# A change to a kernel

A Trainium2 kernel in Tile for eight cores. Each change is traced through the code before it is run; then its result is given, and at the end why.

## The inputs

From the reference program:

~~~python
kernel_name = 'mk_cond_resid_d2_seqx_r2_c152d2'
~~~

The reference program's inputs, by name, type and shape, before any split over the cores:

~~~text
x: bfloat16 [4, 1024, 1024]
fside_BxSx1_0: bfloat16 [4, 1024, 1]
cond_2048: bfloat16 [4, 1024]
L1_cond_W_emb: bfloat16 [1024, 2048]
L1_cond_b_emb: bfloat16 [2048]
L1_cond_g_norm: bfloat16 [1024]
L1_cond_W_qkv: bfloat16 [1024, 3072]
L1_cond_g_q: bfloat16 [64]
L1_cond_g_k: bfloat16 [64]
L1_cond_W_out: bfloat16 [1024, 1024]
~~~

## The kernel

This version passes the check below.

~~~python
import numpy as np
import concourse.bass as bass
import concourse.tile as tile
from concourse import mybir
from concourse.libnrt import (
    PhysicalAddress,
    get_dma_mask_from_physical,
    logical_to_physical_core_id,
)
from concourse.masks import make_identity
F32 = mybir.dt.float32
BF16 = mybir.dt.bfloat16
AF = mybir.ActivationFunctionType
ALU = mybir.AluOpType
AX = mybir.AxisListType
P = 128
K_TOP = 10240
SAMPLE_TARGET = 2340
GRID_S = [0.5 / 4096, 0.72 / 4096, 0.88 / 4096, 1.04 / 4096, 1.3 / 4096, 1.8 / 4096]
GRID_E = [0.84, 0.89, 0.925, 0.96, 1.0]
GRID_2 = [0.994, 0.997, 1.0, 1.003, 1.006]
GRID_3 = [0.9988, 0.9994, 1.0, 1.0006, 1.0012]
PAIR = ("core_a", "core_b")
ALL = ("core_a", "core_b", "hbm")
def input_shard_spec():
    return {
        "x": (PAIR, None, None),
        "fside_BxSx1_0": (PAIR, None, None),
        "L1_cond_W_emb": (None, ALL),
        "L1_cond_b_emb": (ALL,),
    }
def _peer(arm, rank):
    lg = arm.logical - arm.logical % 8 + rank
    phys = logical_to_physical_core_id(lg, arm.pa.node_id, trn_type="TRN2")
    pa = PhysicalAddress.from_phys(phys, arm.pa.node_id)
    return pa, get_dma_mask_from_physical(arm.pa.phys, phys)
def kernel(tc, ins, outs):
    nc = tc.nc
    from contextlib import ExitStack
    with ExitStack() as es:
        _body(es, tc, nc, ins, outs[0])
def _body(es, tc, nc, ins, out):
    x, fs, cond = ins["x"], ins["fside_BxSx1_0"], ins["cond_2048"]
    w_emb, b_emb = ins["L1_cond_W_emb"], ins["L1_cond_b_emb"]
    w_qkv, w_out = ins["L1_cond_W_qkv"], ins["L1_cond_W_out"]
    g_norm, g_q, g_k = ins["L1_cond_g_norm"], ins["L1_cond_g_q"], ins["L1_cond_g_k"]
    cst = es.enter_context(tc.sbuf_pool(name="cst", bufs=1))
    wts = es.enter_context(tc.sbuf_pool(name="wts", bufs=1))
    big = es.enter_context(tc.sbuf_pool(name="big", bufs=1))
    sm = es.enter_context(tc.sbuf_pool(name="sm", bufs=4))
    al = es.enter_context(tc.sbuf_pool(name="al", bufs=1))
    wk = es.enter_context(tc.sbuf_pool(name="wk", bufs=2))
    pmm = es.enter_context(tc.psum_pool(name="pmm", bufs=2))
    pss = es.enter_context(tc.psum_pool(name="pss", bufs=5))
    pso = es.enter_context(tc.psum_pool(name="pso", bufs=1))
    dram = es.enter_context(tc.tile_pool(name="dram", bufs=1, space=bass.MemoryType.DRAM))
    pid = nc.partition_id()
    batch = pid // 2
    half = pid % 2
    nc.scalar.preload_act_table_set("natural_log_exp_and_others")
    ident = cst.tile([P, P], BF16, name="ident")
    make_identity(nc, ident[:])
    ident_f = cst.tile([P, P], F32, name="ident_f")
    make_identity(nc, ident_f[:])
    ones_f = cst.tile([P, P], F32, name="ones_f")
    nc.gpsimd.memset(ones_f[:], 1.0)
    half_f = cst.tile([P, P], F32, name="half_f")
    nc.gpsimd.memset(half_f[:], 0.5)
    bones = cst.tile([P, P], BF16, name="bones")
    nc.gpsimd.memset(bones[:], 0.0)
    nc.gpsimd.memset(bones[0:64, 0:64], 1.0)
    nc.gpsimd.memset(bones[64:128, 64:128], 1.0)
    eps = cst.tile([P, 1], F32, name="eps")
    nc.gpsimd.memset(eps[:], 1e-6)
    neg = cst.tile([P, P], F32, name="neg")
    nc.gpsimd.memset(neg[:], -3.0e38)
    own0 = half * 512
    oth0 = 512 - half * 512
    xt = big.tile([P, 4, 1024], BF16, name="xt")
    st = cst.tile([P, 4], BF16, name="st")
    trow = cst.tile([P, 1024], BF16, name="trow")
    for r in range(4):
        nc.sync.dma_start(out=xt[:, r, :], in_=x[0, bass.ds(own0 + r * P, P), :])
        if r == 0:
            nc.scalar.dma_start(out=trow[:], in_=cond[bass.ds(batch, 1), :].to_broadcast([P, 1024]))
    nc.scalar.dma_start(out=st[:], in_=fs[0, bass.ds(own0, 512), :].rearrange("(r p) o -> p (r o)", p=P))
    wemb_t = al.tile([P, 8, 256], BF16, name="wemb_t", offset=40960)
    cond_t = cst.tile([4, 1024], BF16, name="cond_t")
    nc.scalar.dma_start(out=cond_t[:], in_=cond[:, :])
    nc.scalar.dma_start(out=wemb_t[:], in_=w_emb.rearrange("(k p) n -> p k n", p=P))
    bemb_t = cst.tile([4, 256], BF16, name="bemb_t")
    nc.scalar.dma_start(out=bemb_t[:], in_=b_emb.rearrange("(o n) -> o n", o=1).to_broadcast([4, 256]))
    eye4 = nc.inline_tensor(np.eye(4, dtype=np.float32), name="eye4")
    bsel = cst.tile([4, 1], F32, name="bsel")
    nc.scalar.dma_start(out=bsel[:], in_=eye4[bass.ds(batch, 1), :].rearrange("o b -> b o"))
    gn = cst.tile([P, 8], BF16, name="gn")
    nc.scalar.dma_start(out=gn[:], in_=g_norm.rearrange("(k p) -> p k", p=P))
    gqk = cst.tile([P, 2], BF16, name="gqk")
    for j, g in enumerate((g_q, g_k)):
        for i in range(2):
            nc.scalar.dma_start(out=gqk[64 * i : 64 * i + 64, j : j + 1], in_=g.rearrange("(p o) -> p o", o=1))
    consts = nc.inline_tensor(np.tile(np.concatenate([np.array(GRID_S + GRID_E + GRID_2 + GRID_3, dtype=np.float32), np.arange(1, 9, dtype=np.float32)]), (P, 1)), name="consts")
    gr = cst.tile([P, len(GRID_S) + len(GRID_E) + len(GRID_2) + len(GRID_3) + 8], F32, name="gr")
    nc.scalar.dma_start(out=gr[:], in_=consts[:, :])
    wqkv_t = wts.tile([P, 8, 3072], BF16, name="wqkv_t")
    wv = w_qkv.rearrange("(k p) n -> p k n", p=P)
    for part in (1, 2, 0):
        nc.sync.dma_start(out=wqkv_t[:, :, part * 1024 : part * 1024 + 1024], in_=wv[:, :, part * 1024 : part * 1024 + 1024])
    wout_t = wts.tile([P, 8, 1024], BF16, name="wout_t")
    nc.sync.dma_start(out=wout_t[:], in_=w_out.rearrange("(k p) n -> p k n", p=P))
    gg = cst.tile([P, 1], F32, name="gg")
    nc.vector.tensor_scalar(gg[:], gqk[:, 0:1], gqk[:, 1:2], None, ALU.mult)
    nc.vector.tensor_scalar(gg[:], gg[:], 0.125, None, ALU.mult)
    ss_mine = cst.tile([4, 256], F32, name="ss_mine")
    ss_all = cst.tile([4, 8, 256], F32, name="ss_all")
    samp = cst.tile([P, 2, 128], F32, name="samp")
    cand = cst.tile([P, 2, 132], F32, name="cand")
    k_peer = big.tile([P, 8, 512], BF16, name="k_peer")
    v_own = big.tile([P, 4, 16, 65], BF16, name="v_own")
    v_peer = big.tile([P, 4, 16, 65], BF16, name="v_peer")
    recv = dram.tile([7, 512, 1024], BF16, name="recv")
    nc.gpsimd.memset(v_own[:, :, :, 64:65], 1.0)
    cc = es.enter_context(
        tc.collective(
            replica_groups=[list(range(8))],
            shared_outs=[ss_all[:], samp[:, 1, :], cand[:, 1, :], k_peer[:], v_peer[:], recv[:]],
            sems=6,
        )
    )
    s_ss, s_k, s_v, s_o, s_smp, s_cand = cc.sems
    def swap(dst, src, sem):
        for arm in tc.SwitchCoreId([mybir.EngineType.Pool], n=128):
            pa, mask = _peer(arm, (arm.logical % 8) ^ 1)
            cc.remote_dma(dst, src, remote_sem=sem, pid=pa.pnc, routing_id=pa.rid, dma_engine_mask=mask)
            cc.wait_inc(sem, mask.bit_count(), acquire=[dst])
    v = al.tile([P, 4, 1024], F32, name="v", offset=0)
    exs = [al.tile([P, 1024], F32, name=f"ex{i}", offset=16384 + 4096 * i) for i in range(2)]
    sqs = [al.tile([P, 1024], BF16, name=f"sq{i}", offset=40960 + 2048 * i) for i in range(2)]
    ws = [al.tile([P, 1024], F32, name=f"w{i}", offset=24576 + 4096 * i) for i in range(3)]
    junk_a = al.tile([P, 1024], BF16, name="junk_a", offset=36864)
    junk_v = al.tile([P, 256], F32, name="junk_v", offset=38912)
    def gate_values(xr, sr, vr, base, ex):
        m1 = wk.tile([P, 512], BF16, name="m1", bufs=1)
        nc.vector.tensor_max(m1[:], xr[:, 0:512], xr[:, 512:1024])
        m2 = wk.tile([P, 256], BF16, name="m2", bufs=1)
        nc.vector.tensor_max(m2[:], m1[:, 0:256], m1[:, 256:512])
        m3 = wk.tile([P, 128], BF16, name="m3", bufs=1)
        nc.vector.tensor_max(m3[:], m2[:, 0:128], m2[:, 128:256])
        nmx = sm.tile([P, 1], F32, name="nmx")
        nc.vector.tensor_reduce(nmx[:], m3[:], AX.X, ALU.max, negate=True)
        ssum = sm.tile([P, 1], F32, name="ssum")
        nc.scalar.activation(ex[:], xr, AF.Exp, bias=nmx[:], accum_out=ssum[:])
        ci = sm.tile([P, 1], F32, name="ci")
        nc.vector.reciprocal(ci[:], ssum[:])
        nc.vector.tensor_scalar(ci[:], ci[:], sr, 1.0 / 32.0, ALU.mult, ALU.mult)
        nc.vector.scalar_tensor_tensor(vr, ex[:], ci[:], trow[:], ALU.mult, ALU.mult)
        nc.vector.copy_predicated(vr[:, bass.ds(base, P)], ident_f[:].bitcast(mybir.dt.uint32), neg[:])
    for r in range(4):
        gate_values(xt[:, r, :], st[:, r : r + 1], v[:, r, :], own0 + r * P, exs[r % 2])
        for j in range(4):
            c0 = 256 * r + 64 * j
            nc.vector.max(samp[:, 0, (4 * r + j) * 8 : (4 * r + j) * 8 + 8], v[:, r, c0 : c0 + 64])
    swap(samp[:, 1, :], samp[:, 0, :], s_smp)
    def count_grid(data, tg, n, nd):
        cnt = sm.tile([P, 8], F32, name="cnt")
        ntg = sm.tile([P, 8], F32, name="ntg")
        nc.vector.tensor_scalar(ntg[:, nd:n], tg[:, nd:n], -1.0, None, ALU.mult)
        for g in range(n):
            if g < nd:
                nc.vector.tensor_scalar(junk_v[:].rearrange("p (a b) -> p a b", a=2), data, tg[:, g : g + 1], None, ALU.is_ge, ALU.add, accum_out=cnt[:, g : g + 1])
            else:
                nc.scalar.activation(junk_a[:, 0:256].rearrange("p (a b) -> p a b", a=2), data, AF.Sign, bias=ntg[:, g : g + 1], accum_out=cnt[:, g : g + 1])
        nc.vector.tensor_scalar(cnt[:, nd:n], cnt[:, nd:n], 0.5, 128.0, ALU.mult, ALU.add)
        c_ps = pmm.tile([P, 8], F32, tag="mm", name="c_ps")
        nc.tensor.matmul(c_ps[:, 0:n], lhsT=ones_f[:], rhs=cnt[:, 0:n], start=True, stop=True)
        return c_ps
    def interp(tg, c_ps, n, target, sub):
        num = sm.tile([P, 8], F32, name="num")
        nc.vector.tensor_scalar(num[:, 0:n], c_ps[:, 0:n], target, sub, ALU.subtract, ALU.add)
        den = sm.tile([P, 8], F32, name="den")
        nc.vector.tensor_sub(den[:, 0 : n - 1], num[:, 0 : n - 1], num[:, 1:n])
        nc.vector.tensor_scalar(den[:, 0 : n - 1], den[:, 0 : n - 1], 1.0, None, ALU.max)
        nc.vector.reciprocal(den[:, 0 : n - 1], den[:, 0 : n - 1])
        nc.vector.tensor_mul(num[:, 0 : n - 1], num[:, 0 : n - 1], den[:, 0 : n - 1])
        nc.vector.tensor_scalar(num[:, 0 : n - 1], num[:, 0 : n - 1], 0.0, 1.0, ALU.max, ALU.min)
        dt_ = sm.tile([P, 8], F32, name="dt_")
        nc.vector.tensor_sub(dt_[:, 0 : n - 1], tg[:, 1:n], tg[:, 0 : n - 1])
        acc = sm.tile([P, 1], F32, name="acc")
        nc.vector.scalar_tensor_tensor(den[:, 0 : n - 1], num[:, 0 : n - 1], 1.0, dt_[:, 0 : n - 1], ALU.mult, ALU.mult, accum_out=acc[:])
        t = sm.tile([P, 1], F32, name="t")
        nc.vector.tensor_add(t[:], acc[:], tg[:, 0:1])
        return t
    def grid(base, off, n):
        tg = sm.tile([P, 8], F32, name="tg")
        nc.vector.tensor_scalar(tg[:, 0:n], gr[:, off : off + n], base[:], None, ALU.mult)
        return tg
    et_ps = pmm.tile([P, 8, 4], BF16, tag="mm", name="et_ps")
    for k in range(8):
        nc.tensor.transpose(et_ps[:, k, :], cond_t[:, k * P : k * P + P], ident[0:4, 0:4])
    embT = cst.tile([P, 8, 4], BF16, name="embT")
    nc.vector.tensor_copy(embT[:], et_ps[:])
    ss_ps = pmm.tile([4, 256], F32, tag="mm", name="ss_ps")
    for k in range(8):
        nc.tensor.matmul(ss_ps[:], lhsT=embT[:, k, :], rhs=wemb_t[:, k, :], start=k == 0, stop=k == 7)
    nc.vector.tensor_add(ss_mine[:], ss_ps[:], bemb_t[:])
    inc = cc.remote_dma_broadcast_einops(ss_all[:], ss_mine[:], remote_sem=s_ss, repeat="R p f -> S p R f")
    cc.wait_inc(s_ss, inc, acquire=[ss_all[:]])
    sst_ps = pmm.tile([P, 16], F32, tag="mm", name="sst_ps")
    for j in range(16):
        nc.tensor.matmul(sst_ps[:, j : j + 1], lhsT=ss_all[:, j // 2, (j % 2) * P : (j % 2) * P + P], rhs=bsel[:], start=True, stop=True)
    a_t = cst.tile([P, 8], F32, name="a_t")
    b_t = cst.tile([P, 8], F32, name="b_t")
    nc.vector.scalar_tensor_tensor(a_t[:], sst_ps[:, 0:8], 1.0, gn[:], ALU.add, ALU.mult)
    nc.vector.tensor_copy(b_t[:], sst_ps[:, 8:16])
    sv = samp[:].rearrange("p a (s e) -> p a s e", e=8)
    sg = sm.tile([P, 1], F32, name="sg")
    nc.vector.tensor_reduce(sg[:], sv[:, :, :, 0], AX.XY, ALU.add)
    t0_ps = pmm.tile([P, 1], F32, tag="mm", name="t0_ps")
    nc.tensor.matmul(t0_ps[:], lhsT=ones_f[:], rhs=sg[:], start=True, stop=True)
    n = len(GRID_S)
    tg = grid(t0_ps, 0, n)
    t_hi = interp(tg, count_grid(samp[:], tg, n, 4), n, float(SAMPLE_TARGET), 0.0)
    nt_hi = sm.tile([P, 1], F32, name="nt_hi")
    nc.vector.tensor_scalar(nt_hi[:], t_hi[:], -1.0, None, ALU.mult)
    for i, r in enumerate((3, 0, 1, 2)):
        w = ws[i % 3]
        if r == 3:
            w = ws[2]
            nc.gpsimd.tensor_scalar(w[:], v[:, r, :], t_hi[:], None, ALU.is_lt)
            nc.gpsimd.tensor_mul(w[:], w[:], v[:, r, :])
        else:
            w = ws[r % 2]
            nc.vector.scalar_tensor_tensor(w[:], v[:, r, :], t_hi[:], v[:, r, :], ALU.is_lt, ALU.mult)
        nc.scalar.activation(junk_a[:], v[:, r, :], AF.Sign, bias=nt_hi[:], accum_out=cand[:, 0, 128 + r : 129 + r])
        if r != 3:
            for j in range(4):
                nc.vector.max(cand[:, 0, (4 * r + j) * 8 : (4 * r + j) * 8 + 8], w[:, 256 * j : 256 * j + 256])
    for j in range(4):
        nc.vector.max(cand[:, 0, (12 + j) * 8 : (12 + j) * 8 + 8], ws[2][:, 256 * j : 256 * j + 256])
    swap(cand[:, 1, :], cand[:, 0, :], s_cand)
    sg2 = sm.tile([P, 1], F32, name="sg2")
    nc.vector.tensor_reduce(sg2[:], cand[:, :, 128:132], AX.XY, ALU.add)
    m_ps = pmm.tile([P, 1], F32, tag="mm", name="m_ps")
    nc.tensor.matmul(m_ps[:], lhsT=half_f[:], rhs=sg2[:], start=True, stop=True)
    rank = sm.tile([P, 1], F32, name="rank")
    nc.vector.tensor_scalar(rank[:], m_ps[:], -1.0, float(K_TOP - 524288), ALU.mult, ALU.add)
    E = cand[:, :, 0:128]
    off = len(GRID_S)
    t_e = t_hi
    for gi, gd in enumerate((GRID_E, GRID_2, GRID_3)):
        n = len(gd)
        tg = grid(t_e, off, n)
        off += n
        t_e = interp(tg, count_grid(E, tg, n, 3), n, rank[:], 4.5 if gi == 2 else 0.0)
    c2 = sm.tile([P, 1], F32, name="c2")
    w2 = wk.tile([P, 2, 128], F32, name="w2", bufs=1)
    nc.vector.tensor_scalar(w2[:], E, t_e[:], None, ALU.is_ge, ALU.add, accum_out=c2[:])
    c2_ps = pmm.tile([P, 1], F32, tag="mm", name="c2_ps")
    nc.tensor.matmul(c2_ps[:], lhsT=ones_f[:], rhs=c2[:], start=True, stop=True)
    nc.vector.scalar_tensor_tensor(w2[:], E, t_e[:], E, ALU.is_lt, ALU.mult)
    top = sm.tile([P, 8], F32, name="top")
    nc.vector.max(top[:], w2[:].rearrange("p a b -> p (a b)"))
    f_ps = pss.tile([P, 3, P], F32, tag="s", name="f_ps")
    for j in range(3):
        nc.tensor.matmul(f_ps[:, j, :], lhsT=top[:, j : j + 1].to_broadcast([P, P]), rhs=ident_f[:], start=True, stop=True)
    srt = sm.tile([P, 8], F32, name="srt")
    nc.vector.max(srt[:], f_ps[:].rearrange("p a b -> p (a b)"))
    mm = sm.tile([P, 1], F32, name="mm")
    nc.vector.tensor_sub(mm[:], rank[:], c2_ps[:])
    sel = sm.tile([P, 8], F32, name="sel")
    thr = cst.tile([P, 1], F32, name="thr")
    nc.vector.scalar_tensor_tensor(sel[:], gr[:, off : off + 8], mm[:], srt[:], ALU.is_equal, ALU.mult, accum_out=thr[:])
    chk = sm.tile([P, 2], F32, name="chk")
    nc.vector.tensor_scalar(w2[:], E, thr[:], None, ALU.is_ge, ALU.add, accum_out=chk[:, 0:1])
    j16 = sm.tile([P, 2, 16], F32, name="j16")
    cv = E.rearrange("p a (s e) -> p a s e", e=8)
    nc.vector.tensor_scalar(j16[:], cv[:, :, :, 7], thr[:], None, ALU.is_ge, ALU.add, accum_out=chk[:, 1:2])
    k_ps = pmm.tile([P, 2], F32, tag="mm", name="k_ps")
    nc.tensor.matmul(k_ps[:], lhsT=ones_f[:], rhs=chk[:], start=True, stop=True)
    bad = sm.tile([P, 3], F32, name="bad")
    nc.vector.tensor_scalar(bad[:, 0:1], k_ps[:, 0:1], rank[:], None, ALU.not_equal)
    nc.vector.tensor_scalar(bad[:, 1:2], thr[:], 0.0, None, ALU.is_le)
    nc.vector.tensor_copy(bad[:, 2:3], k_ps[:, 1:2])
    badi = cst.tile([P, 1], mybir.dt.int32, name="badi")
    bads = sm.tile([P, 1], F32, name="bads")
    nc.vector.tensor_reduce(bads[:], bad[:], AX.X, ALU.add)
    nc.vector.tensor_copy(badi[:], bads[:])
    xp = big.tile([P, 4, 1024], F32, name="xp")
    xn = big.tile([P, 4, 1024], BF16, name="xn")
    xnT = al.tile([P, 8, 512], BF16, name="xnT", offset=16384)
    k_own = al.tile([P, 8, 512], BF16, name="k_own", offset=0)
    qT = al.tile([P, 8, 512], BF16, name="qT", offset=8192)
    def norm_rows():
        for r in range(4):
            nc.vector.scalar_tensor_tensor(xp[:, r, :], v[:, r, :], thr[:], xt[:, r, :], ALU.is_ge, ALU.add)
            sq = sqs[r % 2]
            ms = sm.tile([P, 1], F32, name="ms")
            nc.scalar.activation(sq[:], xp[:, r, :], AF.Square, accum_out=ms[:])
            rs = sm.tile([P, 1], F32, name="rs")
            nc.scalar.activation(rs[:], ms[:], AF.Ln, bias=eps[:], scale=1.0 / 1024)
            nc.scalar.activation(rs[:], rs[:], AF.Exp, scale=-0.5)
            nc.vector.tensor_scalar(xn[:, r, :], xp[:, r, :], rs[:], None, ALU.mult)
    norm_rows()
    flag = nc.values_load(badi[0:1, 0:1], min_val=0, max_val=1 << 24)
    with tc.If(flag != 0):
        vp = al.tile([P, 4, 1024], F32, name="vp", offset=24576)
        sp_ = sm.tile([P, 4], BF16, name="sp_")
        nc.sync.dma_start(out=sp_[:], in_=fs[0, bass.ds(oth0, 512), :].rearrange("(r p) o -> p (r o)", p=P))
        for r in range(4):
            xq = sqs[0]
            nc.sync.dma_start(out=xq[:], in_=x[0, bass.ds(oth0 + r * P, P), :])
            gate_values(xq[:], sp_[:, r : r + 1], vp[:, r, :], oth0 + r * P, exs[0])
        mx = sm.tile([P, 2], F32, name="mx")
        nc.vector.tensor_reduce(mx[:, 0:1], trow[:], AX.X, ALU.max, apply_absolute_value=True)
        sa = sm.tile([P, 8], F32, name="sa")
        nc.vector.tensor_copy(sa[:, 0:4], st[:])
        nc.vector.tensor_copy(sa[:, 4:8], sp_[:])
        nc.vector.tensor_reduce(mx[:, 1:2], sa[:], AX.X, ALU.max, apply_absolute_value=True)
        b_ps = pmm.tile([P, 1], F32, tag="mm", name="b_ps")
        nc.tensor.matmul(b_ps[:], lhsT=ones_f[:], rhs=mx[:, 1:2], start=True, stop=True)
        hi = cst.tile([P, 1], F32, name="hi")
        nc.vector.tensor_scalar(hi[:], b_ps[:], mx[:, 0:1], None, ALU.mult)
        nc.vector.tensor_scalar(thr[:], hi[:], -1.0, None, ALU.mult)
        with tc.For_i(0, 52, 1):
            mid = sm.tile([P, 1], F32, name="mid")
            nc.vector.tensor_scalar(mid[:], thr[:], hi[:], 0.5, ALU.add, ALU.mult)
            bcn = sm.tile([P, 2], F32, name="bcn")
            for j, src in enumerate((v, vp)):
                nc.vector.tensor_scalar(xn[:], src[:], mid[:], None, ALU.is_ge, ALU.add, accum_out=bcn[:, j : j + 1])
            bc_ps = pmm.tile([P, 1], F32, tag="mm", name="bc_ps")
            for j in range(2):
                nc.tensor.matmul(bc_ps[:], lhsT=ones_f[:], rhs=bcn[:, j : j + 1], start=j == 0, stop=j == 1)
            ge = sm.tile([P, 2], F32, name="ge")
            nc.vector.tensor_scalar(ge[:, 0:1], bc_ps[:], float(K_TOP), None, ALU.is_ge)
            nc.vector.tensor_scalar(ge[:, 1:2], bc_ps[:], float(K_TOP), None, ALU.is_lt)
            nc.vector.copy_predicated(thr[:], ge[:, 0:1].bitcast(mybir.dt.uint32), mid[:])
            nc.vector.copy_predicated(hi[:], ge[:, 1:2].bitcast(mybir.dt.uint32), mid[:])
        norm_rows()
    for k in range(8):
        nc.gpsimd.tensor_add(wout_t[:, k, k * P : k * P + P], wout_t[:, k, k * P : k * P + P], ident[:])
    for k in range(8):
        tp = pmm.tile([P, 512], BF16, tag="mm", name="tp")
        for r in range(4):
            nc.tensor.transpose(tp[:, r * P : r * P + P], xn[:, r, k * P : k * P + P], ident[:])
        nc.vector.tensor_scalar(xnT[:, k, :], tp[:], a_t[:, k : k + 1], b_t[:, k : k + 1], ALU.mult, ALU.add)
    def qk_chunk(c, which, dst, g):
        ps = pss.tile([P, 512], F32, tag="s", name="ps")
        col = which * 1024 + c * P
        for k in range(8):
            nc.tensor.matmul(ps[:], lhsT=wqkv_t[:, k, col : col + P], rhs=xnT[:, k, :], start=k == 0, stop=k == 7)
        s2 = wk.tile([P, 512], BF16, name="s2")
        nc.scalar.activation(s2[:], ps[:], AF.Square)
        ps2 = pmm.tile([P, 512], F32, tag="mm", name="ps2")
        nc.tensor.matmul(ps2[:], lhsT=bones[:], rhs=s2[:], start=True, stop=True)
        rr = wk.tile([P, 512], F32, name="rr")
        nc.scalar.activation(rr[:], ps2[:], AF.Ln, bias=eps[:], scale=1.0 / 64)
        nc.scalar.activation(rr[:], rr[:], AF.Exp, scale=-0.5)
        if g is None:
            nc.vector.tensor_mul(dst[:, c, :], ps[:], rr[:])
        else:
            nc.vector.scalar_tensor_tensor(dst[:, c, :], ps[:], g[:], rr[:], ALU.mult, ALU.mult)
    for c in range(8):
        qk_chunk(c, 1, k_own, None)
    for r in range(4):
        for n in range(2):
            ps = pss.tile([P, 512], F32, tag="s", name="ps")
            for k in range(8):
                nc.tensor.matmul(ps[:], lhsT=xnT[:, k, r * P : r * P + P], rhs=wqkv_t[:, k, 2048 + n * 512 : 2560 + n * 512], start=k == 0, stop=k == 7)
            nc.vector.tensor_copy(v_own[:, r, 8 * n : 8 * n + 8, 0:64], ps[:].rearrange("p (h d) -> p h d", d=64))
    swap(k_peer[:], k_own[:], s_k)
    swap(v_peer[:], v_own[:], s_v)
    for c in range(8):
        qk_chunk(c, 0, qT, gg)
    QC = 256
    ptt = [[al.tile([P, 8, QC], BF16, name=f"pt{j}{i}", offset=24576 + 4096 * (2 * j + i)) for i in range(2)] for j in range(2)]
    NQ = QC // P
    fin = xn
    for qc in range(512 // QC):
        q0 = qc * QC
        o_n = wk.tile([P, NQ, 1024], BF16, name="o_n")
        for c in range(8):
            pts = ptt[c % 2]
            for g in range(4):
                kt0 = 2 * g
                src = k_own if kt0 < 4 else k_peer
                sps = []
                for i in range(2):
                    sp_i = pss.tile([P, 2, QC], F32, tag="s", name=f"sp{i}")
                    sps.append(sp_i)
                for j in range(2):
                    kk = (kt0 + j) % 4
                    for i in range(2):
                        hs = slice(64 * i, 64 * i + 64)
                        nc.tensor.matmul(sps[i][:, j, :], lhsT=src[hs, c, kk * P : kk * P + P], rhs=qT[hs, c, q0 : q0 + QC], start=True, stop=True)
                for i in range(2):
                    nc.scalar.activation(pts[i][:, kt0 : kt0 + 2, :], sps[i][:], AF.Exp)
            op = pso.tile([P, 2, NQ, 65], F32, name="op")
            for i in range(2):
                for q in range(NQ):
                    for kt in range(8):
                        vs = v_own if kt < 4 else v_peer
                        nc.tensor.matmul(op[:, i, q, :], lhsT=pts[i][:, kt, q * P : q * P + P], rhs=vs[:, kt % 4, 2 * c + i, :], start=kt == 0, stop=kt == 7)
            ri = sm.tile([P, 2, NQ, 1], F32, name="ri")
            nc.vector.reciprocal(ri[:], op[:, :, :, 64:65])
            for i in range(2):
                nc.vector.tensor_mul(o_n[:, :, (2 * c + i) * 64 : (2 * c + i) * 64 + 64], op[:, i, :, 0:64], ri[:, i].to_broadcast([P, NQ, 64]))
        for q in range(NQ):
            r = qc * NQ + q
            oT = wk.tile([P, 8, P], BF16, name="oT", bufs=1)
            tp = pmm.tile([P, 8, P], BF16, tag="mm", name="tp2")
            for c in range(8):
                nc.tensor.transpose(tp[:, c, :], o_n[:, q, c * P : c * P + P], ident[:])
            nc.vector.tensor_copy(oT[:], tp[:])
            for n in range(2):
                ps = pmm.tile([P, 512], F32, tag="mm", name="psf")
                for c in range(8):
                    nc.tensor.matmul(ps[:], lhsT=oT[:, c, :], rhs=wout_t[:, c, n * 512 : n * 512 + 512], start=c == 0, stop=c == 7)
                nc.vector.tensor_add(fin[:, r, n * 512 : n * 512 + 512], ps[:], xp[:, r, n * 512 : n * 512 + 512])
    outv = out.rearrange("b (h s) n -> (b h) s n", h=2)
    for r in range(4):
        nc.sync.dma_start(out=outv[0, r * P : r * P + P, :], in_=fin[:, r, :])
    for arm in tc.SwitchCoreId([mybir.EngineType.Pool, mybir.EngineType.SP], n=128):
        me = arm.logical % 8
        if me != 0:
            pa, mask = _peer(arm, 0)
            for r in range(4):
                cc.remote_dma(recv[me - 1, r * P : r * P + P, :], fin[:, r, :], remote_sem=s_o, pid=pa.pnc, routing_id=pa.rid, dma_engine_mask=mask)
        else:
            tot = sum(4 * get_dma_mask_from_physical(_peer(arm, q)[0].phys, arm.pa.phys).bit_count() for q in range(1, 8))
            cc.wait_inc(s_o, tot, acquire=[recv[:]])
            for q in range(1, 8):
                nc.sync.dma_start(out=outv[q, :, :], in_=recv[q - 1, :, :])
~~~

## The check

Each version is built for the chip and then run in the instruction-level simulator with its race detector on. The run must end, and the outputs must be finite and agree with the reference within bounds. A version can fail by a data race, a semaphore race, a deadlock, NaN or inf, wrong values, a read of memory that it has not written, or a refusal by the build. The simulator fills memory that was never written with NaN and refuses most reads of bytes that still belong to an earlier tile. Tile gives a tile its slot at its first write; tiles of one tag take their slots in the order in which the code first writes them, while other ready work may be reordered; a deadlock over slots is found when the kernel is built. The race detector takes semaphore waits and drains, with what follows from them, as order. Queue order serves between TensorE's matmuls and transposes, except in the row-tile case below; on another engine it does not order a compute instruction's write after an earlier compute instruction's read, whatever the distance. It also counts as data races, when nothing orders them, two engines on one PSUM bank and 32-partition quadrant, reads included; two matmuls from different row tiles of one tiling mode into one bank and quadrant; and two Pool instructions in which different Q7 cores both read or both write the same 16 partitions, the cores being counted from each operand's start partition. A wait on an engine's compute instruction covers its earlier compute instructions. Most reads of SBUF or PSUM bytes last written under another tensor's name are refused, padding included.

## Change 1, to the kernel above

~~~diff
--- before.py
+++ after.py
@@ -16,10 +16,10 @@
 P = 128
 K_TOP = 10240
 SAMPLE_TARGET = 2340
-GRID_S = [0.5 / 4096, 0.72 / 4096, 0.88 / 4096, 1.04 / 4096, 1.3 / 4096, 1.8 / 4096]
-GRID_E = [0.84, 0.89, 0.925, 0.96, 1.0]
-GRID_2 = [0.994, 0.997, 1.0, 1.003, 1.006]
-GRID_3 = [0.9988, 0.9994, 1.0, 1.0006, 1.0012]
+GRID_S = [r / 4096 for r in (0.5, 0.75, 0.92, 1.06, 1.2, 1.7)]
+GRID_E = [0.82, 0.89, 0.92, 0.945, 0.97, 1.0]
+GRID_2 = [1.0 - 0.00045 * j for j in range(15, -1, -1)]
+WINDOW = 60.0
 PAIR = ("core_a", "core_b")
 ALL = ("core_a", "core_b", "hbm")
 def input_shard_spec():
@@ -64,8 +64,10 @@
     make_identity(nc, ident_f[:])
     ones_f = cst.tile([P, P], F32, name="ones_f")
     nc.gpsimd.memset(ones_f[:], 1.0)
-    half_f = cst.tile([P, P], F32, name="half_f")
-    nc.gpsimd.memset(half_f[:], 0.5)
+    nhalf_f = cst.tile([P, P], F32, name="nhalf_f")
+    nc.gpsimd.memset(nhalf_f[:], -0.5)
+    c128 = cst.tile([P, 4], F32, name="c128")
+    nc.gpsimd.memset(c128[:], 128.0)
     bones = cst.tile([P, P], BF16, name="bones")
     nc.gpsimd.memset(bones[:], 0.0)
     nc.gpsimd.memset(bones[0:64, 0:64], 1.0)
@@ -79,40 +81,40 @@
     xt = big.tile([P, 4, 1024], BF16, name="xt")
     st = cst.tile([P, 4], BF16, name="st")
     trow = cst.tile([P, 1024], BF16, name="trow")
-    for r in range(4):
+    nc.sync.dma_start(out=xt[:, 0, :], in_=x[0, bass.ds(own0, P), :])
+    nc.scalar.dma_start(out=st[:], in_=fs[0, bass.ds(own0, 512), :].rearrange("(r p) o -> p (r o)", p=P))
+    for r in range(1, 4):
         nc.sync.dma_start(out=xt[:, r, :], in_=x[0, bass.ds(own0 + r * P, P), :])
-        if r == 0:
-            nc.scalar.dma_start(out=trow[:], in_=cond[bass.ds(batch, 1), :].to_broadcast([P, 1024]))
-    nc.scalar.dma_start(out=st[:], in_=fs[0, bass.ds(own0, 512), :].rearrange("(r p) o -> p (r o)", p=P))
+    nc.scalar.dma_start(out=trow[:], in_=cond[bass.ds(batch, 1), :].to_broadcast([P, 1024]))
+    n_gr = len(GRID_S) + len(GRID_E) + len(GRID_2) + 8
+    consts = nc.inline_tensor(np.tile(np.concatenate([np.array(GRID_S + GRID_E + GRID_2, dtype=np.float32), np.arange(1, 9, dtype=np.float32)]), (P, 1)), name="consts")
+    gr = cst.tile([P, n_gr], F32, name="gr")
+    nc.sync.dma_start(out=gr[:], in_=consts[:, :])
     wemb_t = al.tile([P, 8, 256], BF16, name="wemb_t", offset=40960)
     cond_t = cst.tile([4, 1024], BF16, name="cond_t")
-    nc.scalar.dma_start(out=cond_t[:], in_=cond[:, :])
-    nc.scalar.dma_start(out=wemb_t[:], in_=w_emb.rearrange("(k p) n -> p k n", p=P))
-    bemb_t = cst.tile([4, 256], BF16, name="bemb_t")
-    nc.scalar.dma_start(out=bemb_t[:], in_=b_emb.rearrange("(o n) -> o n", o=1).to_broadcast([4, 256]))
+    nc.sync.dma_start(out=cond_t[:], in_=cond[:, :])
+    bemb_t = cst.tile([P, 2], BF16, name="bemb_t")
+    nc.sync.dma_start(out=bemb_t[:], in_=b_emb.rearrange("(j p) -> p j", p=P))
+    nc.sync.dma_start(out=wemb_t[:], in_=w_emb.rearrange("(k p) n -> p k n", p=P))
+    wqkv_t = wts.tile([P, 8, 3072], BF16, name="wqkv_t")
+    wv = w_qkv.rearrange("(k p) n -> p k n", p=P)
+    wout_t = wts.tile([P, 8, 1024], BF16, name="wout_t")
+    def load_qkv(part, after=None):
+        if after is not None:
+            nc.gpsimd.tensor_copy(wqkv_t[0:1, 0, part * 1024 : part * 1024 + 1], after)
+        nc.sync.dma_start(out=wqkv_t[:, :, part * 1024 : part * 1024 + 1024], in_=wv[:, :, part * 1024 : part * 1024 + 1024])
+    load_qkv(1)
     eye4 = nc.inline_tensor(np.eye(4, dtype=np.float32), name="eye4")
-    bsel = cst.tile([4, 1], F32, name="bsel")
-    nc.scalar.dma_start(out=bsel[:], in_=eye4[bass.ds(batch, 1), :].rearrange("o b -> b o"))
+    bsel = cst.tile([P, 4], F32, name="bsel")
+    nc.sync.dma_start(out=bsel[:], in_=eye4[bass.ds(batch, 1), :].to_broadcast([P, 4]))
     gn = cst.tile([P, 8], BF16, name="gn")
-    nc.scalar.dma_start(out=gn[:], in_=g_norm.rearrange("(k p) -> p k", p=P))
+    nc.sync.dma_start(out=gn[:], in_=g_norm.rearrange("(k p) -> p k", p=P))
     gqk = cst.tile([P, 2], BF16, name="gqk")
     for j, g in enumerate((g_q, g_k)):
         for i in range(2):
-            nc.scalar.dma_start(out=gqk[64 * i : 64 * i + 64, j : j + 1], in_=g.rearrange("(p o) -> p o", o=1))
-    consts = nc.inline_tensor(np.tile(np.concatenate([np.array(GRID_S + GRID_E + GRID_2 + GRID_3, dtype=np.float32), np.arange(1, 9, dtype=np.float32)]), (P, 1)), name="consts")
-    gr = cst.tile([P, len(GRID_S) + len(GRID_E) + len(GRID_2) + len(GRID_3) + 8], F32, name="gr")
-    nc.scalar.dma_start(out=gr[:], in_=consts[:, :])
-    wqkv_t = wts.tile([P, 8, 3072], BF16, name="wqkv_t")
-    wv = w_qkv.rearrange("(k p) n -> p k n", p=P)
-    for part in (1, 2, 0):
-        nc.sync.dma_start(out=wqkv_t[:, :, part * 1024 : part * 1024 + 1024], in_=wv[:, :, part * 1024 : part * 1024 + 1024])
-    wout_t = wts.tile([P, 8, 1024], BF16, name="wout_t")
-    nc.sync.dma_start(out=wout_t[:], in_=w_out.rearrange("(k p) n -> p k n", p=P))
-    gg = cst.tile([P, 1], F32, name="gg")
-    nc.vector.tensor_scalar(gg[:], gqk[:, 0:1], gqk[:, 1:2], None, ALU.mult)
-    nc.vector.tensor_scalar(gg[:], gg[:], 0.125, None, ALU.mult)
-    ss_mine = cst.tile([4, 256], F32, name="ss_mine")
-    ss_all = cst.tile([4, 8, 256], F32, name="ss_all")
+            nc.sync.dma_start(out=gqk[64 * i : 64 * i + 64, j : j + 1], in_=g.rearrange("(p o) -> p o", o=1))
+    ss_mine = cst.tile([P, 8], F32, name="ss_mine")
+    ss_all = cst.tile([P, 8, 8], F32, name="ss_all")
     samp = cst.tile([P, 2, 128], F32, name="samp")
     cand = cst.tile([P, 2, 132], F32, name="cand")
     k_peer = big.tile([P, 8, 512], BF16, name="k_peer")
@@ -137,17 +139,17 @@
     exs = [al.tile([P, 1024], F32, name=f"ex{i}", offset=16384 + 4096 * i) for i in range(2)]
     sqs = [al.tile([P, 1024], BF16, name=f"sq{i}", offset=40960 + 2048 * i) for i in range(2)]
     ws = [al.tile([P, 1024], F32, name=f"w{i}", offset=24576 + 4096 * i) for i in range(3)]
+    ws = [ws[0], ws[0], ws[1], ws[2]]
     junk_a = al.tile([P, 1024], BF16, name="junk_a", offset=36864)
     junk_v = al.tile([P, 256], F32, name="junk_v", offset=38912)
-    def gate_values(xr, sr, vr, base, ex):
-        m1 = wk.tile([P, 512], BF16, name="m1", bufs=1)
-        nc.vector.tensor_max(m1[:], xr[:, 0:512], xr[:, 512:1024])
-        m2 = wk.tile([P, 256], BF16, name="m2", bufs=1)
-        nc.vector.tensor_max(m2[:], m1[:, 0:256], m1[:, 256:512])
-        m3 = wk.tile([P, 128], BF16, name="m3", bufs=1)
-        nc.vector.tensor_max(m3[:], m2[:, 0:128], m2[:, 128:256])
+    def gate_values(xr, sr, vr, base, ex, pool_max=False):
+        eng = nc.gpsimd if pool_max else nc.vector
+        m1 = wk.tile([P, 512], BF16, name="m1")
+        eng.tensor_max(m1[:], xr[:, 0:512], xr[:, 512:1024])
+        m2 = wk.tile([P, 256], BF16, name="m2")
+        eng.tensor_max(m2[:], m1[:, 0:256], m1[:, 256:512])
         nmx = sm.tile([P, 1], F32, name="nmx")
-        nc.vector.tensor_reduce(nmx[:], m3[:], AX.X, ALU.max, negate=True)
+        nc.vector.tensor_reduce(nmx[:], m2[:], AX.X, ALU.max, negate=True)
         ssum = sm.tile([P, 1], F32, name="ssum")
         nc.scalar.activation(ex[:], xr, AF.Exp, bias=nmx[:], accum_out=ssum[:])
         ci = sm.tile([P, 1], F32, name="ci")
@@ -161,115 +163,116 @@
             c0 = 256 * r + 64 * j
             nc.vector.max(samp[:, 0, (4 * r + j) * 8 : (4 * r + j) * 8 + 8], v[:, r, c0 : c0 + 64])
     swap(samp[:, 1, :], samp[:, 0, :], s_smp)
-    def count_grid(data, tg, n, nd):
-        cnt = sm.tile([P, 8], F32, name="cnt")
-        ntg = sm.tile([P, 8], F32, name="ntg")
-        nc.vector.tensor_scalar(ntg[:, nd:n], tg[:, nd:n], -1.0, None, ALU.mult)
-        for g in range(n):
-            if g < nd:
-                nc.vector.tensor_scalar(junk_v[:].rearrange("p (a b) -> p a b", a=2), data, tg[:, g : g + 1], None, ALU.is_ge, ALU.add, accum_out=cnt[:, g : g + 1])
-            else:
-                nc.scalar.activation(junk_a[:, 0:256].rearrange("p (a b) -> p a b", a=2), data, AF.Sign, bias=ntg[:, g : g + 1], accum_out=cnt[:, g : g + 1])
-        nc.vector.tensor_scalar(cnt[:, nd:n], cnt[:, nd:n], 0.5, 128.0, ALU.mult, ALU.add)
-        c_ps = pmm.tile([P, 8], F32, tag="mm", name="c_ps")
-        nc.tensor.matmul(c_ps[:, 0:n], lhsT=ones_f[:], rhs=cnt[:, 0:n], start=True, stop=True)
-        return c_ps
-    def interp(tg, c_ps, n, target, sub):
-        num = sm.tile([P, 8], F32, name="num")
-        nc.vector.tensor_scalar(num[:, 0:n], c_ps[:, 0:n], target, sub, ALU.subtract, ALU.add)
-        den = sm.tile([P, 8], F32, name="den")
-        nc.vector.tensor_sub(den[:, 0 : n - 1], num[:, 0 : n - 1], num[:, 1:n])
-        nc.vector.tensor_scalar(den[:, 0 : n - 1], den[:, 0 : n - 1], 1.0, None, ALU.max)
-        nc.vector.reciprocal(den[:, 0 : n - 1], den[:, 0 : n - 1])
-        nc.vector.tensor_mul(num[:, 0 : n - 1], num[:, 0 : n - 1], den[:, 0 : n - 1])
-        nc.vector.tensor_scalar(num[:, 0 : n - 1], num[:, 0 : n - 1], 0.0, 1.0, ALU.max, ALU.min)
-        dt_ = sm.tile([P, 8], F32, name="dt_")
-        nc.vector.tensor_sub(dt_[:, 0 : n - 1], tg[:, 1:n], tg[:, 0 : n - 1])
-        acc = sm.tile([P, 1], F32, name="acc")
-        nc.vector.scalar_tensor_tensor(den[:, 0 : n - 1], num[:, 0 : n - 1], 1.0, dt_[:, 0 : n - 1], ALU.mult, ALU.mult, accum_out=acc[:])
-        t = sm.tile([P, 1], F32, name="t")
-        nc.vector.tensor_add(t[:], acc[:], tg[:, 0:1])
-        return t
-    def grid(base, off, n):
-        tg = sm.tile([P, 8], F32, name="tg")
-        nc.vector.tensor_scalar(tg[:, 0:n], gr[:, off : off + n], base[:], None, ALU.mult)
-        return tg
     et_ps = pmm.tile([P, 8, 4], BF16, tag="mm", name="et_ps")
     for k in range(8):
         nc.tensor.transpose(et_ps[:, k, :], cond_t[:, k * P : k * P + P], ident[0:4, 0:4])
     embT = cst.tile([P, 8, 4], BF16, name="embT")
     nc.vector.tensor_copy(embT[:], et_ps[:])
-    ss_ps = pmm.tile([4, 256], F32, tag="mm", name="ss_ps")
-    for k in range(8):
-        nc.tensor.matmul(ss_ps[:], lhsT=embT[:, k, :], rhs=wemb_t[:, k, :], start=k == 0, stop=k == 7)
-    nc.vector.tensor_add(ss_mine[:], ss_ps[:], bemb_t[:])
+    ss_ps = pmm.tile([P, 2, 4], F32, tag="mm", name="ss_ps")
+    for j in range(2):
+        for k in range(8):
+            nc.tensor.matmul(ss_ps[:, j, :], lhsT=wemb_t[:, k, j * P : j * P + P], rhs=embT[:, k, :], start=k == 0, stop=k == 7)
+    for j in range(2):
+        nc.vector.tensor_scalar(ss_mine[:, 4 * j : 4 * j + 4], ss_ps[:, j, :], bemb_t[:, j : j + 1], None, ALU.add)
     inc = cc.remote_dma_broadcast_einops(ss_all[:], ss_mine[:], remote_sem=s_ss, repeat="R p f -> S p R f")
-    cc.wait_inc(s_ss, inc, acquire=[ss_all[:]])
-    sst_ps = pmm.tile([P, 16], F32, tag="mm", name="sst_ps")
-    for j in range(16):
-        nc.tensor.matmul(sst_ps[:, j : j + 1], lhsT=ss_all[:, j // 2, (j % 2) * P : (j % 2) * P + P], rhs=bsel[:], start=True, stop=True)
-    a_t = cst.tile([P, 8], F32, name="a_t")
-    b_t = cst.tile([P, 8], F32, name="b_t")
-    nc.vector.scalar_tensor_tensor(a_t[:], sst_ps[:, 0:8], 1.0, gn[:], ALU.add, ALU.mult)
-    nc.vector.tensor_copy(b_t[:], sst_ps[:, 8:16])
+    def count_grid(data, tg, n, nd):
+        cnt = sm.tile([P, 8], F32, name="cnt")
+        for g in range(n):
+            if g < nd:
+                nc.vector.tensor_scalar(junk_v[:].rearrange("p (a b) -> p a b", a=2), data, tg[:, g : g + 1], None, ALU.is_ge, ALU.add, accum_out=cnt[:, g : g + 1])
+            else:
+                nc.scalar.activation(junk_a[:, 0:256].rearrange("p (a b) -> p a b", a=2), data, AF.Sign, bias=tg[:, g : g + 1], scale=-1.0, accum_out=cnt[:, g : g + 1])
+        c_ps = pmm.tile([P, 8], F32, tag="mm", name="c_ps")
+        nc.tensor.matmul(c_ps[:, 0:nd], lhsT=ones_f[:], rhs=cnt[:, 0:nd], start=True, stop=True)
+        nc.tensor.matmul(c_ps[:, nd:n], lhsT=ones_f[:], rhs=c128[:, 0 : n - nd], start=True, stop=False)
+        nc.tensor.matmul(c_ps[:, nd:n], lhsT=nhalf_f[:], rhs=cnt[:, nd:n], start=False, stop=True)
+        return c_ps
+    def interp(tg, off, c_ps, n, target, sub, nxt, n2):
+        tgn0 = sm.tile([P, 16], F32, name="tgn0")
+        nc.gpsimd.tensor_scalar(tgn0[:, 0:n2], gr[:, nxt : nxt + n2], tg[:, 0:1], None, ALU.mult)
+        dt_ = sm.tile([P, 16], F32, name="dt_")
+        nc.gpsimd.tensor_sub(dt_[:, 0 : n - 1], tg[:, 1:n], tg[:, 0 : n - 1])
+        num = sm.tile([P, 16], F32, name="num")
+        nc.vector.tensor_scalar(num[:, 0:n], c_ps[:, 0:n], target, sub, ALU.subtract, ALU.add)
+        den = sm.tile([P, 16], F32, name="den")
+        nc.vector.scalar_tensor_tensor(den[:, 0 : n - 1], num[:, 0 : n - 1], 0.25, num[:, 1:n], ALU.add, ALU.subtract)
+        nc.vector.reciprocal(den[:, 0 : n - 1], den[:, 0 : n - 1])
+        nc.vector.scalar_tensor_tensor(num[:, 0 : n - 1], num[:, 0 : n - 1], 0.0, den[:, 0 : n - 1], ALU.max, ALU.mult)
+        acc = sm.tile([P, 1], F32, name="acc")
+        nc.vector.scalar_tensor_tensor(den[:, 0 : n - 1], num[:, 0 : n - 1], 1.0, dt_[:, 0 : n - 1], ALU.min, ALU.mult, accum_out=acc[:])
+        tgn = sm.tile([P, 16], F32, name="tgn")
+        nc.vector.scalar_tensor_tensor(tgn[:, 0:n2], gr[:, nxt : nxt + n2], acc[:], tgn0[:, 0:n2], ALU.mult, ALU.add)
+        return tgn
+    n_s, n_e, n_2 = len(GRID_S), len(GRID_E), len(GRID_2)
+    one_c = n_s + n_e + n_2
     sv = samp[:].rearrange("p a (s e) -> p a s e", e=8)
     sg = sm.tile([P, 1], F32, name="sg")
     nc.vector.tensor_reduce(sg[:], sv[:, :, :, 0], AX.XY, ALU.add)
     t0_ps = pmm.tile([P, 1], F32, tag="mm", name="t0_ps")
     nc.tensor.matmul(t0_ps[:], lhsT=ones_f[:], rhs=sg[:], start=True, stop=True)
-    n = len(GRID_S)
-    tg = grid(t0_ps, 0, n)
-    t_hi = interp(tg, count_grid(samp[:], tg, n, 4), n, float(SAMPLE_TARGET), 0.0)
-    nt_hi = sm.tile([P, 1], F32, name="nt_hi")
-    nc.vector.tensor_scalar(nt_hi[:], t_hi[:], -1.0, None, ALU.mult)
-    for i, r in enumerate((3, 0, 1, 2)):
-        w = ws[i % 3]
-        if r == 3:
-            w = ws[2]
-            nc.gpsimd.tensor_scalar(w[:], v[:, r, :], t_hi[:], None, ALU.is_lt)
-            nc.gpsimd.tensor_mul(w[:], w[:], v[:, r, :])
-        else:
-            w = ws[r % 2]
-            nc.vector.scalar_tensor_tensor(w[:], v[:, r, :], t_hi[:], v[:, r, :], ALU.is_lt, ALU.mult)
-        nc.scalar.activation(junk_a[:], v[:, r, :], AF.Sign, bias=nt_hi[:], accum_out=cand[:, 0, 128 + r : 129 + r])
-        if r != 3:
-            for j in range(4):
-                nc.vector.max(cand[:, 0, (4 * r + j) * 8 : (4 * r + j) * 8 + 8], w[:, 256 * j : 256 * j + 256])
-    for j in range(4):
-        nc.vector.max(cand[:, 0, (12 + j) * 8 : (12 + j) * 8 + 8], ws[2][:, 256 * j : 256 * j + 256])
+    tgs = sm.tile([P, 8], F32, name="tgs")
+    nc.vector.tensor_scalar(tgs[:, 0:n_s], gr[:, 0:n_s], t0_ps[:], None, ALU.mult)
+    load_qkv(2, samp[0:1, 1, 0:1])
+    tge = interp(tgs, 0, count_grid(samp[:], tgs, n_s, 3), n_s, float(SAMPLE_TARGET), 0.0, n_s, n_e)
+    t_hi = tge[:, n_e - 1 : n_e]
+    for r in (3, 2):
+        nc.gpsimd.tensor_scalar(ws[r][:], v[:, r, :], t_hi, None, ALU.is_lt)
+        nc.gpsimd.tensor_mul(ws[r][:], ws[r][:], v[:, r, :])
+    for r in (0, 1, 3, 2):
+        if r < 2:
+            nc.vector.scalar_tensor_tensor(ws[r][:], v[:, r, :], t_hi, v[:, r, :], ALU.is_lt, ALU.mult)
+        nc.scalar.activation(junk_a[:], v[:, r, :], AF.Sign, bias=t_hi, scale=-1.0, accum_out=cand[:, 0, 128 + r : 129 + r])
+        for j in range(4):
+            nc.vector.max(cand[:, 0, (4 * r + j) * 8 : (4 * r + j) * 8 + 8], ws[r][:, 256 * j : 256 * j + 256])
     swap(cand[:, 1, :], cand[:, 0, :], s_cand)
     sg2 = sm.tile([P, 1], F32, name="sg2")
     nc.vector.tensor_reduce(sg2[:], cand[:, :, 128:132], AX.XY, ALU.add)
     m_ps = pmm.tile([P, 1], F32, tag="mm", name="m_ps")
-    nc.tensor.matmul(m_ps[:], lhsT=half_f[:], rhs=sg2[:], start=True, stop=True)
+    nc.tensor.matmul(m_ps[:], lhsT=nhalf_f[:], rhs=sg2[:], start=True, stop=True)
     rank = sm.tile([P, 1], F32, name="rank")
     nc.vector.tensor_scalar(rank[:], m_ps[:], -1.0, float(K_TOP - 524288), ALU.mult, ALU.add)
     E = cand[:, :, 0:128]
-    off = len(GRID_S)
-    t_e = t_hi
-    for gi, gd in enumerate((GRID_E, GRID_2, GRID_3)):
-        n = len(gd)
-        tg = grid(t_e, off, n)
-        off += n
-        t_e = interp(tg, count_grid(E, tg, n, 3), n, rank[:], 4.5 if gi == 2 else 0.0)
+    load_qkv(0, cand[0:1, 1, 0:1])
+    nc.sync.dma_start(out=wout_t[:], in_=w_out.rearrange("(k p) n -> p k n", p=P))
+    tg2 = interp(tge, n_s, count_grid(E, tge, n_e, 3), n_e, rank[:], float(WINDOW), n_s + n_e, n_2)
+    t_w = tg2[:, n_2 - 1 : n_2]
+    w2 = wk.tile([P, 2, 128], F32, name="w2")
+    nc.vector.scalar_tensor_tensor(w2[:], E, t_w, E, ALU.is_lt, ALU.mult)
+    few = sm.tile([P, 8], F32, name="few")
+    nc.vector.max(few[:], w2[:].rearrange("p a b -> p (a b)"))
+    cw = sm.tile([P, 1], F32, name="cw")
+    nc.vector.tensor_scalar(w2[:], E, t_w, None, ALU.is_ge, ALU.add, accum_out=cw[:])
+    cw_ps = pmm.tile([P, 1], F32, tag="mm", name="cw_ps")
+    nc.tensor.matmul(cw_ps[:], lhsT=ones_f[:], rhs=cw[:], start=True, stop=True)
+    rank2 = sm.tile([P, 1], F32, name="rank2")
+    nc.vector.tensor_sub(rank2[:], rank[:], cw_ps[:])
+    ge2 = sm.tile([P, n_2, 8], F32, name="ge2")
+    nc.vector.tensor_tensor(ge2[:], few[:].unsqueeze(1).to_broadcast([P, n_2, 8]), tg2[:, 0:n_2].unsqueeze(2).to_broadcast([P, n_2, 8]), ALU.is_ge)
+    cg2 = sm.tile([P, n_2], F32, name="cg2")
+    nc.vector.tensor_reduce(cg2[:], ge2[:], AX.X, ALU.add)
+    c2g_ps = pmm.tile([P, 16], F32, tag="mm", name="c2g_ps")
+    nc.tensor.matmul(c2g_ps[:, 0:n_2], lhsT=ones_f[:], rhs=cg2[:], start=True, stop=True)
+    tg3 = interp(tg2, 0, c2g_ps, n_2, rank2[:], 4.5, one_c, 1)
+    t_e = tg3[:, 0:1]
+    few2 = sm.tile([P, 8], F32, name="few2")
     c2 = sm.tile([P, 1], F32, name="c2")
-    w2 = wk.tile([P, 2, 128], F32, name="w2", bufs=1)
-    nc.vector.tensor_scalar(w2[:], E, t_e[:], None, ALU.is_ge, ALU.add, accum_out=c2[:])
+    nc.vector.tensor_scalar(few2[:], few[:], t_e, None, ALU.is_ge, ALU.add, accum_out=c2[:])
     c2_ps = pmm.tile([P, 1], F32, tag="mm", name="c2_ps")
     nc.tensor.matmul(c2_ps[:], lhsT=ones_f[:], rhs=c2[:], start=True, stop=True)
-    nc.vector.scalar_tensor_tensor(w2[:], E, t_e[:], E, ALU.is_lt, ALU.mult)
+    few3 = sm.tile([P, 8], F32, name="few3")
+    nc.vector.scalar_tensor_tensor(few3[:], few[:], t_e, few[:], ALU.is_lt, ALU.mult)
     top = sm.tile([P, 8], F32, name="top")
-    nc.vector.max(top[:], w2[:].rearrange("p a b -> p (a b)"))
+    nc.vector.max(top[:], few3[:])
     f_ps = pss.tile([P, 3, P], F32, tag="s", name="f_ps")
     for j in range(3):
         nc.tensor.matmul(f_ps[:, j, :], lhsT=top[:, j : j + 1].to_broadcast([P, P]), rhs=ident_f[:], start=True, stop=True)
     srt = sm.tile([P, 8], F32, name="srt")
     nc.vector.max(srt[:], f_ps[:].rearrange("p a b -> p (a b)"))
     mm = sm.tile([P, 1], F32, name="mm")
-    nc.vector.tensor_sub(mm[:], rank[:], c2_ps[:])
+    nc.vector.tensor_sub(mm[:], rank2[:], c2_ps[:])
     sel = sm.tile([P, 8], F32, name="sel")
     thr = cst.tile([P, 1], F32, name="thr")
-    nc.vector.scalar_tensor_tensor(sel[:], gr[:, off : off + 8], mm[:], srt[:], ALU.is_equal, ALU.mult, accum_out=thr[:])
+    nc.vector.scalar_tensor_tensor(sel[:], gr[:, one_c : one_c + 8], mm[:], srt[:], ALU.is_equal, ALU.mult, accum_out=thr[:])
     chk = sm.tile([P, 2], F32, name="chk")
     nc.vector.tensor_scalar(w2[:], E, thr[:], None, ALU.is_ge, ALU.add, accum_out=chk[:, 0:1])
     j16 = sm.tile([P, 2, 16], F32, name="j16")
@@ -338,6 +341,18 @@
         norm_rows()
     for k in range(8):
         nc.gpsimd.tensor_add(wout_t[:, k, k * P : k * P + P], wout_t[:, k, k * P : k * P + P], ident[:])
+    cc.wait_inc(s_ss, inc, acquire=[ss_all[:]])
+    sst = cst.tile([P, 16, 4], F32, name="sst")
+    nc.vector.tensor_mul(sst[:], ss_all[:].rearrange("p r (j b) -> p (r j) b", b=4), bsel[:].unsqueeze(1).to_broadcast([P, 16, 4]))
+    sst_r = cst.tile([P, 16], F32, name="sst_r")
+    nc.vector.tensor_reduce(sst_r[:], sst[:], AX.X, ALU.add)
+    a_t = cst.tile([P, 8], F32, name="a_t")
+    b_t = cst.tile([P, 8], F32, name="b_t")
+    nc.vector.scalar_tensor_tensor(a_t[:], sst_r[:, 0:8], 1.0, gn[:], ALU.add, ALU.mult)
+    nc.vector.tensor_copy(b_t[:], sst_r[:, 8:16])
+    gg = cst.tile([P, 1], F32, name="gg")
+    nc.vector.tensor_scalar(gg[:], gqk[:, 0:1], gqk[:, 1:2], None, ALU.mult)
+    nc.vector.tensor_scalar(gg[:], gg[:], 0.125, None, ALU.mult)
     for k in range(8):
         tp = pmm.tile([P, 512], BF16, tag="mm", name="tp")
         for r in range(4):
~~~

### Trace

1. Hunks in order.
- Grids: GRID_S 6 entries, GRID_E 6, GRID_2 16; GRID_3 gone, WINDOW = 60.
- Constants: `half_f` becomes `nhalf_f` (-0.5); `c128` [P,4] is new.
- Loads: most move to the SP queue. `bemb_t` is [P,2], `bsel` [P,4], `ss_mine` [P,8], `ss_all` [P,8,8]. `load_qkv` paces weights with a one-element Pool copy.
- `ws` becomes a four-entry list over three tiles; `m1`, `m2` get two buffers; `m3` goes.
- Embedding product is transposed; the `s_ss` wait and a_t/b_t/gg move after the `If`.
- `count_grid` folds sign counts in PSUM; `interp` returns the next grid.
- The search uses a window: `few`, `rank2`, `ge2`, `cg2`, `tg3`.

2. Constant indices. `gr` has 6+6+16+8 = 36 columns. `one_c` = 28, where `np.arange(1, 9)` begins, so `gr[:, 28]` is 1.0 and `gr[:, 28:36]` is 1..8. `interp(tg2, 0, c2g_ps, n_2, rank2[:], 4.5, one_c, 1)` thus yields a single threshold. GRID_2 runs upward from 0.99325 to 1.0, so `tg2[:, n_2 - 1]` is the unscaled threshold. The indices agree.

3. Embedding layout. `ss_ps[:, j, :]` takes lhsT `wemb_t[:, k, j*P : j*P+P]` (128x128) and rhs `embT[:, k, :]` (128x4), giving 128x4. Feature of rank r is 256r+128j+p, which is 128(2r+j)+p. `"p r (j b) -> p (r j) b"` with b=4 matches the column `4 * j + b`, and (r j) is 2r+j in 0..15. Columns 0:8 form the scale and 8:16 the shift, as k indexes them later. `bsel` holds the one-hot row on all partitions, and multiply then X-reduce selects the batch. `"(j p) -> p j"` gives the bias the same feature order. Values agree.

4. PSUM groups in `ss_ps`: two column groups share a bank. The j=0 group completes all eight k before j=1's `start=k == 0` clears bits. The Trainium skill's PSUM page says `first_mm` clears bits, not data, so the finished j=0 sums stay. No loss.

5. `c_ps`: columns 0:3 complete first; columns 3:6 start with 128 and then accumulate `nhalf_f`. The c128 sum is 128·128 = 16384, half of the 32768 candidates. Sign of (tg − data), summed, is (lt − ge); times −0.5 it is (ge − lt)/2. The sum is the count of ge. `c128[:, 0 : n - nd]` needs 3 of 4 columns. Exact.

6. Could the c128 matmul, ready earlier, overtake the first one, whose start would then clear columns 3:6 before the accumulation? Accesses to one bank inside one tile by TensorE are kept in queue order by Tile, so program order holds. Even a bad count here only spoils a threshold estimate. The final `chk` compares the exact number of E at or above `thr` with `rank`, and a mismatch raises `flag`, whose branch bisects exactly. Neither path reaches a wrong output.

7. Rank sign. `scale=-1.0, bias=t_hi` sums lt − ge; `nhalf_f` turns it into (ge − lt)/2; `rank` = 10240 − 524288 − that. With 1048576 pair elements, ge = 524288 + (ge − lt)/2, so rank = K − ge. The −3e38 diagonal gives sign +1, counted as lt. Correct.

8. `interp`: den = num[i] + 0.25 − num[i+1], at least 0.25 for falling counts, so the reciprocal is finite. max 0, times the reciprocal, min 1, times dt, accumulated: the fraction walk as before. `tgn` = gr·acc + gr·tg0. GpSimd computes `tgn0` and `dt_` from SBUF only; each VectorE instruction has at most one PSUM tensor. With n=16, `num`, `den`, `dt_` are 16 wide and `c2g_ps` is 16. Before these reads `tgn[:, 0:n2]` is filled with n2 = 6, 16, 1, exactly what is read. Nothing unwritten.

9. Window search. `few` holds the eight largest per partition below `t_w`, `rank2` = rank − count(E ≥ t_w), about 60. Could more than eight fall in one partition and distort `cg2`? Yes in principle, but `chk` counts over all of E, so that ends in the fallback. `nc.vector.max(top[:], few3[:])` has exactly eight inputs. `ge2` is 16x8 on both broadcast operands; reducing X gives 16. Shapes fit.

10. `ws` = [w0, w0, w1, w2]. Order of use is 0, 1, 3, 2. Row 1's write of w0 follows row 0's four max reads, and Tile supplies the WAR wait. Pool writes w2 and w1, at 32768 and 28672, while DVE uses 24576; `junk_a` begins at 36864. Disjoint. The list's `ws[r]` matches writer and reader for each r.

11. Slots. `tgn`, `tgn0`, `dt_`, `num`, `den` are each first written three times with four buffers; `cnt` twice. `tge` holds its slot until its last reader, and no later tile of its tag has to wait for it. In "mm" (two buffers) each of et_ps, ss_ps, t0_ps, c_ps, m_ps, c_ps, cw_ps, c2g_ps, c2_ps has its reader without needing a later tile of the tag. No slot cycle.

12. `load_qkv(2, samp[0:1, 1, 0:1])`: a Pool cast into one bf16 element, then the SP DMA overwrites it. Tile orders that WAW by semaphore. `samp[:, 1]` and `cand[:, 1]` were acquired by the swap waits above. The copy starts at partition 0, core 0, and is disjoint from columns 1024:2048 in flight. `wqkv_t` part 0 is filled before the q chunks through RAW.

13. Moved wait. `cc.wait_inc(s_ss, inc, ...)` now sits after the cand swap and the `If`. Does anything in between need it? Readers of `ss_all` are `sst` only, after the wait. Every core issues its broadcast before its cand swap, and nothing it waits on follows another core's `s_ss` wait, so no cycle. `s_ss` has one batch of increments and one wait; other traffic uses other semaphores. `gg`, `a_t`, `b_t` are written before `xnT` and `qk_chunk`.

14. Overlaid names: `wemb_t` at 40960 is last read by the ss matmuls, then `sqs` writes there; `xnT` follows `exs`. Space: `ss_all` falls from 8192 to 256 bytes per partition, `ss_mine` from 1024 to 32, against about 2.3 KB more in wk and a few KB in sm (`ge2` 4x512). Net growth is nil or negative.

15. Weighing. No step leaves an open fault. The riskiest new access is the late read of `ss_all` across the conditional, closed by `cc.wait_inc(s_ss, inc, acquire=[ss_all[:]])`; next is the accumulation in `c_ps`, kept by queue order and backed by `chk`. The remaining risk is a builder limit on the broadcast views or a poor grid with its fallback. The forecast is a pass.

Verdict before the run: it passes the check (chance of passing: 77 in 100).

### Result

The version passed the check.

## Why change 1 passed

A near version deadlocked:

~~~text
concourse.bass_interp.DeadlockException: Deadlock detected!
Tile w2_203 (needed by I-598, InstTensorScalarPtr from kernel.py::219) is waiting for a slot of tag 'offset=16384 bytes=4096 bufs=1 align_bytes=32' of pool 'al' (bufs=1); all of that tag's slots are held by ex0_197.
If the tiles on a line above must be live at the same time, raise bufs= for their tag or give some of them another tag.
If tiles on the same bytes must be live at the same time, give one of them other bytes, for example with offset= or a larger ring window.
[cut]
~~~

From that version to this one:

~~~diff
--- before.py
+++ after.py
@@ -139,6 +139,6 @@
     exs = [al.tile([P, 1024], F32, name=f"ex{i}", offset=16384 + 4096 * i) for i in range(2)]
     sqs = [al.tile([P, 1024], BF16, name=f"sq{i}", offset=40960 + 2048 * i) for i in range(2)]
-    ws = [al.tile([P, 1024], F32, name=f"w{i}", offset=24576 + 4096 * i) for i in range(2)]
-    ws += [al.tile([P, 1024], F32, name=f"w{i}", offset=16384 + 4096 * (i - 2)) for i in (2, 3)]
+    ws = [al.tile([P, 1024], F32, name=f"w{i}", offset=24576 + 4096 * i) for i in range(3)]
+    ws = [ws[0], ws[0], ws[1], ws[2]]
     junk_a = al.tile([P, 1024], BF16, name="junk_a", offset=36864)
     junk_v = al.tile([P, 256], F32, name="junk_v", offset=38912)
~~~

The easiest place to break is the liveness of the fixed-offset tiles in `al`. `ex0` is written early by `gate_values(..., exs[r % 2])`, and again inside the `If`, by the call ending `exs[0])`. It therefore keeps bytes 16384 to 20479 until the conditional is over. `w2` must be written before that, because the candidates, and through them `flag`, depend on it.

In the near version `w2` lay at offset 16384. The message says that it waits for the slot at `offset=16384 bytes=4096`, held by `ex0_197`. The waiting write, InstTensorScalarPtr, is likely `nc.gpsimd.tensor_scalar(ws[r][:], ...)` at r = 2. `ex0` is released only after the `If`, which needs that write: a cycle. `w3`, at 20480, shared bytes with `ex1`, which the fallback does not use, and the message does not name it.

Here three tiles at 24576, 28672 and 32768 end at 36864, clear of `exs` and `junk_a`, and `ws = [ws[0], ws[0], ws[1], ws[2]]` gives rows 0 and 1 one tile. The overlaying `vp` is first written inside the `If`, after the last read of `ws`. The deciding rule is the message's: a tile waits while its slot is held. The lifetimes come from the code.

On a chip. No chip run of this version is shown, and a pass in the simulator leaves that open.

The trace in hindsight. The forecast was right. Step 10 comes nearest: its offsets recount correctly, 32768 + 4096 = 36864, and the sharing of `w0` by rows 0 and 1 is ordered. It tests `ws` against its own tiles and `junk_a`, but not against `exs` with its late use in the fallback. Step 11 looks for a slot cycle in the `sm` and "mm" tags only, and step 14 names other overlays of `al`, not `vp` over `ws`. The real risk was thus closed in part. Step 6 leans on builder ordering within one tile, which the pass alone does not show as a rule. The pass also settles the doubt in step 15 about the broadcast views. Whether the fallback executed is not shown.

To carry over. When scratch tiles are placed at fixed offsets over another tile's bytes, find the last use of the older tile, conditional branches included. If that use depends on the new tile's write, the build finds a slot deadlock.
